# A change to a kernel

A Trainium2 kernel in raw Bass. Each change is traced through the code before it is run; then its result is given, and at the end why.

## The inputs

From the reference program:

~~~python
kernel_name = 'mk_flamingo_gated_d1_seqx_r8_a998d9'
~~~

The reference program's inputs, by name, type and shape:

~~~text
x: float32 [4, 256, 256]
ctx_1024: float32 [4, 256, 128]
g_xattn: float32 [1]
g_ffn: float32 [1]
L0_xattn_in_proj_w: float32 [256, 128]
L0_xattn_conv_w: float32 [256, 4]
L0_xattn_conv_b: float32 [256]
L0_xattn_x_proj_w: float32 [40, 256]
L0_xattn_dt_proj_w: float32 [256, 8]
L0_xattn_dt_proj_b: float32 [256]
L0_xattn_A_log: float32 [256, 16]
L0_xattn_D: float32 [256]
L0_ffn_gate_w: float32 [256, 8]
L0_ffn_w0: float32 [8, 256, 512]
L0_ffn_w1: float32 [8, 256, 512]
L0_ffn_wo: float32 [8, 512, 256]
L0_ffn_decoder_segment_ids: int32 [4, 256]
L0_ffn_decoder_positions: int32 [4, 256]
~~~

## The kernel

This version passes the check below. Parts that the changes do not touch are left out, as marked.

~~~python
from contextlib import ExitStack
import numpy as np
import concourse.bass as bass
from concourse import mybir
F32 = mybir.dt.float32
F32R = mybir.dt.float32r
I32 = mybir.dt.int32
U32 = mybir.dt.uint32
ALU = mybir.AluOpType
ACT = mybir.ActivationFunctionType
AX_X = mybir.AxisListType.X
P = 128
B, L, DX = 4, 256, 256
DM, DI, DS, DC, DR = 128, 256, 16, 4, 8
E, MH, TOPK = 8, 512, 2
TOK = B * L
NBLK = TOK // P
NQ = 2
QB = B // NQ
QT = QB * L
QBLK = QT // P
CH = P // DS
GRP = 64
NG = DI // GRP
TPG = GRP // CH
TPH = 2 * TPG
SLOTS = (TOK * TOPK - E) // P + E
EPS = 1e-5
PE_POST = (5, 14, 3, 7, 11)
GATE_AT = (20, 36, 52)
RESIDUAL_AT, NORM_AT, XNT_AT, LGT_AT, BEST_AT, PLACE_AT = 40, 46, 50, 54, 58, 62
ROOT_AT = 42
LEAD = 4
AHEAD = 2
RING = 4
def build(nc, x, ctx_1024, g_xattn, g_ffn, in_proj_w, conv_w, conv_b, x_proj_w, dt_proj_w, dt_proj_b,
          A_log, D, gate_w, w0, w1, wo, out):
    stack = ExitStack()
    with stack:
        def sb(name, shape, dt=F32):
            return stack.enter_context(nc.sbuf_tensor(name, shape, dt))
        def sem(name):
            return stack.enter_context(nc.semaphore(name))
        W0 = sb("W0", [P, E, 2, MH])
        W1 = sb("W1", [P, E, 2, MH])
        WO = sb("WO", [P, E, 4, DX])
        early = WO[:, :, :, :].rearrange("p e k n -> p (e k n)")
        taken = [0]
        def early_part(n):
            taken[0] += n
            return early[:, taken[0] - n:taken[0]]
        ctx_sb = early_part(NBLK * DM).rearrange("p (t d) -> p t d", t=NBLK)
        ctxT = early_part(B * (L + DC - 1)).rearrange("p (b l) -> p b l", b=B)
        tapw = early_part(2 * DC * DM).rearrange("p (h k d) -> p h k d", h=2, k=DC)
        tapwT = early_part(2 * DC * P).rearrange("p (h k e) -> p h k e", h=2, k=DC)
        sp_relu, sp_ln, sp_rest = ([early_part(QT) for h in range(2)] for _ in range(3))
        inw = early_part(2 * DM).rearrange("p (h d) -> p h d", h=2)
        assert taken[0] <= E * 4 * DX
        d_parts = sb("d_parts", [P, NQ * NG, QT], F32R)
        du_parts = sb("du_parts", [P, NQ * NG, QT], F32R)
        B_rep = sb("B_rep", [P, NQ, QT])
        C_rep = sb("C_rep", [P, NQ, QT])
        dA = sb("dA", [P, 2, QT])
        states = sb("states", [P, RING, QT])
        early_two, late_two = states[:, 0:2, :], states[:, 2:4, :]
# ... lines 66 to 73 left out
        before = sb("before", [P, P])
        Aneg = sb("Aneg", [P, NQ * NG * TPG])
        Aexp = sb("Aexp", [P, NG * TPG])
# ... lines 77 to 85 left out
        cols = sb("cols", [P, 3, 2])
# ... lines 87 to 132 left out
        eden = sb("eden", [P, NBLK])
        wts = sb("wts", [P, TOPK, NBLK])
        spread_f = hC[:, :, :].rearrange("p i t -> p (i t)")
        sp_exp = [dA[:, h, :] for h in range(2)]
        xn = u[:, :, :, :].rearrange("p q h t -> p (q h t)").rearrange("p (t d) -> p t d", t=NBLK)
        silu_g, hid, hidT, xio = dA, early_two, late_two, hC
        x_tile = [xio[:, i, 0:DX] for i in range(2)]
        xT_tile = [xio[:, i, DX:2 * DX].rearrange("p (k t) -> p k t", k=2) for i in range(2)]
        y_tile = [B_rep[:, 0, i * DX:(i + 1) * DX] for i in range(2)]
        dt_lo = xnT[0:DR, :, :]
        got = [zs, xn]
        PD = [stack.enter_context(nc.psum_tensor(f"PD{i}", [P, 512], F32)) for i in range(2)]
        PU = [stack.enter_context(nc.psum_tensor(f"PU{i}", [P, 512], F32)) for i in range(2)]
        PY = stack.enter_context(nc.psum_tensor("PY", [P, 2, QT], F32))
        PZ = [stack.enter_context(nc.psum_tensor(f"PZ{i}", [P, 512], F32)) for i in range(2)]
        bank = [PD[0][:, :], PD[1][:, :], PU[0][:, :], PU[1][:, :], PY[:, 0, :], PY[:, 1, :], PZ[0][:, :], PZ[1][:, :]]
        delta, du = ([t[:, h, :] for h in range(2)] for t in (early_two, late_two))
        xprojT_ps = [bank[3][:, h * 64:h * 64 + DR + 2 * DS] for h in range(2)]
        dtwT_ps = [bank[3][0:DR, (h + 1) * P:(h + 2) * P] for h in range(2)]
        A_ps = bank[3][:, 3 * P:3 * P + NG * TPG]
        cols_ps = bank[3][:, 3 * P + NG * TPG:3 * P + NG * TPG + 6]
        CONV = [bank[i] for i in (0, 1, 2, 4)]
        DT = [bank[i][0:DR, :] for i in (5, 1)]
        BC = [[bank[6], bank[0]], [bank[5], bank[6]]]
        DRAW = [bank[i] for i in (3, 7, 2, 4)]
        x_slots = nc.dram_tensor("x_slots", [E * TOK, DX], F32, kind="Internal").ap()
        y_slots = nc.dram_tensor("y_slots", [SLOTS * P, DX], F32, kind="Internal").ap()
        ld = {n: sem("ld_" + n) for n in ("ctx", "inw", "convw", "small", "x", "gates", "w")}
        consts = sem("consts")
        tapw_ok, ctxT_ps, ctxT_ok, tapT_ps, tapT_ok = map(sem, ("tapw_ok", "ctxT_ps", "ctxT_ok", "tapT_ps", "tapT_ok"))
        smallT_ps, small_ok, Aexp_ok, Aneg_ok, spread_ok = map(sem, ("smallT_ps", "small_ok", "Aexp_ok", "Aneg_ok", "spread_ok"))
        tanh_ok, stats_ok, std_ok, rstd_ok, zs_ok = map(sem, ("tanh_ok", "stats_ok", "std_ok", "rstd_ok", "zs_ok"))
        conv_ps, u_ok, dt_ps, dt_ok, bc_ps, bc_ok, draw_ps, sp_raw, sp_exp_ok, sp_ln_ok, sp_dve, delta_ok, du_ok = map(
            sem, ("conv_ps", "u_ok", "dt_ps", "dt_ok", "bc_ps", "bc_ok", "draw_ps", "sp_raw", "sp_exp_ok", "sp_ln_ok",
                  "sp_dve", "delta_ok", "du_ok"))
        skip_ok, gz_ok, turned_ps = sem("skip_ok"), sem("gz_ok"), sem("turned_ps")
        dhi_ok, duhi_ok, dlo_ok, dulo_ok = map(sem, ("dhi_ok", "duhi_ok", "dlo_ok", "dulo_ok"))
        d_spread, du_spread, exp_done, dbu_done, scan_done, hc_done, y_done = map(
            sem, ("d_spread", "du_spread", "exp_done", "dbu_done", "scan_done", "hc_done", "y_done"))
        zero_ok, zeroed = sem("zero_ok"), sem("zeroed")
# ... lines 173 to 183 left out
        comb = [sem("comb0"), sem("comb1")]
        stored = sem("stored")
        block = stack.enter_context(nc.Block())
        @block.sync
        def _(sp):
            sp.dma_start(ctx_sb, ctx_1024.rearrange("b (r p) d -> p (b r) d", p=P)).then_inc(ld["ctx"], 16)
            sp.dma_start(inw, in_proj_w.rearrange("(h p) d -> p h d", p=P)).then_inc(ld["inw"], 16)
            sp.dma_start(convw[:, :, :], conv_w.rearrange("(h p) k -> p h k", p=P)).then_inc(ld["convw"], 16)
            sp.dma_start(xs[:, :, :], x.rearrange("b (r p) d -> p (b r) d", p=P)).then_inc(ld["x"], 16)
            sp.wait_ge(ld["small"], 16 * 7)
            sp.wait_ge(ld["x"], 16)
            for e in range(E):
                sp.dma_start(W0[:, e, :, :], w0[e].rearrange("(k p) m -> p k m", p=P)).then_inc(ld["w"], 16)
                sp.dma_start(W1[:, e, :, :], w1[e].rearrange("(k p) m -> p k m", p=P)).then_inc(ld["w"], 16)
            sp.wait_ge(zero_ok, 1)
            for e in range(E):
                sp.dma_start(x_slots[e * TOK:(e + 1) * TOK, :].rearrange("(t p) d -> p t d", p=P),
                             zero[:, :].rearrange("p (o d) -> p o d", o=1).to_broadcast((P, NBLK, DX))).then_inc(zeroed, 16)
            sp.wait_ge(delta_ok, 2 * NQ)
            sp.wait_ge(conv_ps, 4)
            for e in range(E):
                sp.dma_start(WO[:, e, :, :], wo[e].rearrange("(k p) n -> p k n", p=P)).then_inc(ld["w"], 16)
            sp.wait_ge(scattered, 16 * TOPK * NBLK)
            def slot_in(s, i):
                tile = sp.value_load(slot_tab[0:1, 1, bass.ds(s, 1)], min_val=0, max_val=E * NBLK - 1)
                sp.dma_start(x_tile[i], x_slots[bass.ds(tile * P, P), :]).then_inc(x_in[i], 16)
            sp.wait_ge(slots_ok, 1)
            slot_in(0, 0)
            slot_in(1, 1)
            with sp.Fori(0, (SLOTS - 3) // 2) as t:
                for i in range(2):
                    sp.wait_ge(xT_ps, 2 * t + i + 1)
                    slot_in(2 * t + i + 2, i)
            sp.wait_ge(xT_ps, SLOTS - 2)
            slot_in(SLOTS - 1, (SLOTS - 1) % 2)
            for i in range(NBLK):
                sp.wait_ge(comb[1], i + 1)
                sp.dma_start(out[i // 2, (i % 2) * P:(i % 2 + 1) * P, :], xs[:, i, :]).then_inc(stored, 16)
            sp.wait_ge(stored, 16 * NBLK)
        @block.gpsimd
        def _(pool):
# ... lines 225 to 251 left out
            pool.affine_select(out=sum16[:, :, :], in_=sum16[:, :, :], compare_op=ALU.is_ge, fill=0.0, base=DS - 1,
                               pattern=[[-DS * CH, TPH], [DS, P]], channel_multiplier=-1).then_inc(consts, 1)
            pool.wait_ge(smallT_ps, 1)
            pool.memset(zero[:, :], 0.0).then_inc(zero_ok, 1)
            pool.sem_inc(hc_done, RING)
            for q in range(NQ):
                pool.wait_ge(bc_ok, 2 * q + 2)
                with pool.Fori(q * TPH // 2, (q + 1) * TPH // 2) as t:
                    for i in range(RING):
                        n = RING * t + i
                        pool.wait_ge(scan_done, n + 1 + AHEAD)
                        pool.wait_ge(y_done, n + 1)
                        pool.tensor_tensor(hC[:, i % 2, :], states[:, i, :], C_rep[:, q, :],
                                           ALU.mult).then_inc(hc_done, 1)
            pool.wait_ge(zeroed, 16 * E)
            for q in range(NQ):
                pool.wait_ge(xn_ok, (q + 1) * QBLK)
                pool.wait_ge(pos_ok, q + 1)
# ... lines 270 to 283 left out
        def _(act):
# ... lines 285 to 300 left out
            def silu_u(c):
                act.wait_ge(conv_ps, c + 1)
                act.activation(u[:, c // 2, c % 2, :], CONV[c], ACT.Silu, bias=cols[:, 0, c % 2:c % 2 + 1]).then_inc(u_ok, 1)
            def silu_z(i):
                act.activation(zs[:, i, :], xs[:, i, :], ACT.Silu, bias=nmr[:, i:i + 1],
                               scale=rstd[:, 0, i:i + 1]).then_inc(zs_ok, 1)
# ... lines 307 to 311 left out
                silu_u(c)
            for i in range(NBLK - 2, NBLK):
                silu_z(i)
            act.wait_ge(smallT_ps, 1)
            act.activation(Aexp[:, :], A_ps, ACT.Exp).then_inc(Aexp_ok, 1)
            for q in range(NQ):
                if q:
                    act.wait_ge(delta_ok, 2)
                for h in range(2):
                    act.wait_ge(draw_ps, 2 * q + h + 1)
                    act.activation(sp_relu[h], DRAW[2 * q + h], ACT.Relu, bias=cols[:, 1, h:h + 1]).then_inc(sp_raw, 1)
                    act.activation(sp_exp[h], DRAW[2 * q + h], ACT.Abs, bias=cols[:, 1, h:h + 1]).then_inc(sp_raw, 1)
                for h in range(2):
                    act.wait_ge(sp_raw, 4 * q + 2 * h + 2)
                    act.activation(sp_exp[h], sp_exp[h], ACT.Exp, scale=-1.0).then_inc(sp_exp_ok, 1)
                for h in range(2):
                    act.wait_ge(sp_exp_ok, 2 * q + h + 1)
                    act.activation(sp_ln[h], sp_exp[h], ACT.Ln, bias=1.0).then_inc(sp_ln_ok, 1)
                for h in range(2):
                    c = 2 * q + h
                    for parts, src, ready, done in ((d_parts, delta[h], delta_ok, dhi_ok), (du_parts, du[h], du_ok, duhi_ok)):
                        act.wait_ge(ready, c + 1)
                        for k in range(2):
                            rows = slice(GRP * k, GRP * (k + 1))
                            act.activation(parts[rows, q * NG + 2 * h + k, :], src[rows, :], ACT.Copy).then_inc(done, 1)
            act.wait_ge(Aneg_ok, 2)
            act.sem_inc(exp_done, AHEAD)
            def decay(at, end):
                with act.Fori(at // 2, end // 2) as t:
                    for i in range(2):
                        n = 2 * t + i
                        act.wait_ge(d_spread, n + 1)
                        act.wait_ge(scan_done, n + 1)
                        act.activation(dA[:, i, :].rearrange("p (b l) -> p b l", b=QB)[:, :, 1:L],
                                       PD[i][:, :].rearrange("p (b l) -> p b l", b=QB)[:, :, 1:L],
                                       ACT.Exp, scale=Aneg[:, bass.ds(n, 1)]).then_inc(exp_done, 1)
            def root(q):
                act.wait_ge(stats2_ok, (q + 1) * (2 * QBLK + 1))
                act.activation(std[:, 1, q * QBLK:(q + 1) * QBLK], vare[:, 1, q * QBLK:(q + 1) * QBLK], ACT.Sqrt).then_inc(std2_ok, 1)
            def exp_table():
                act.activation(Aexp[0:1, 0:1], tg[0:1, 0:1], ACT.Exp).then_inc(table_ok, 1)
            exp_table()
            decay(0, ROOT_AT)
            root(0)
            act.wait_ge(table_ok, 1)
            exp_table()
# ... lines 358 to 398 left out
        def _(pe):
# ... lines 400 to 412 left out
            pe.transpose(cols_ps, vec_rows[:, :], ident[0:6, 0:6])
            pe.transpose(A_ps, Alog_sb[:, :], ident[0:NG * TPG, 0:NG * TPG]).then_inc(smallT_ps, 1)
            pe.wait_ge(ctxT_ok, 3)
            for c in range(2 * NQ):
                q, h = divmod(c, 2)
                pe.wait_ge(tapT_ok, h + 1)
                for k in range(DC):
# ... lines 420 to 422 left out
            def of_u(w, dest, q, done):
                for h in range(2):
                    mm = pe.matmul(dest, w[h], u[:, q, h, :], start=(h == 0), stop=(h == 1))
                mm.then_inc(done, 1)
            w_dt = [xprojT_dt[:, h, :] for h in range(2)]
            w_B, w_C = ([w[:, h, :, :].rearrange("p c n -> p (c n)") for h in range(2)] for w in (xprojT_B, xprojT_C))
            pe.wait_ge(small_ok, 5)
            pe.wait_ge(Aexp_ok, 1)
            for q in range(NQ):
                pe.wait_ge(u_ok, 2 * q + 2)
                if q:
                    pe.wait_ge(u_ok, 4)
                of_u(w_dt, DT[q], q, dt_ps)
                if q:
                    pe.wait_ge(dt_ok, 1)
                of_u(w_B, BC[q][0], q, bc_ps)
                pe.wait_ge(dt_ok, q + 1)
                for h in range(2):
                    pe.matmul(DRAW[2 * q + h], dtwT[:, h, :], dt_lo[:, q, :], start=True, stop=True).then_inc(draw_ps, 1)
                if q:
                    pe.wait_ge(bc_ok, 1)
                of_u(w_C, BC[q][1], q, bc_ps)
            def spread_tile(g, j, n):
                pe.wait_ge(exp_done, n + 1)
                pe.matmul(PD[j % 2][:, :], spread[:, j, :], d_parts[:, bass.ds(g, 1), :].rearrange("p o t -> p (o t)"),
                          start=True, stop=True).then_inc(d_spread, 1)
                pe.wait_ge(dbu_done, n + 1)
                pe.matmul(PU[j % 2][:, :], spread[:, j, :], du_parts[:, bass.ds(g, 1), :].rearrange("p o t -> p (o t)"),
                          start=True, stop=True).then_inc(du_spread, 1)
            def sum_states(h, j, n):
                pe.wait_ge(hc_done, n + 1 + RING)
                pe.matmul(PY[:, bass.ds(h, 1), :].rearrange("p o t -> p (o t)"), sum16[:, j, :], hC[:, j % 2, :],
                          start=(j == 0), stop=(j == TPH - 1)).then_inc(y_done, 1)
            def half(q, it, last=False, hooks={}):
                if q:
                    pe.wait_ge(gz_ok, it - 1)
                for j in range(TPH):
                    n = it * TPH + j
                    if j + LEAD < TPH or not last:
                        spread_tile(it * 2 + (j + LEAD) // TPG, (j + LEAD) % TPG, n + LEAD)
                    sum_states(it - 2 * q, j, n)
                    if j in hooks:
                        hooks[j]()
            def turn_gz(q):
                pe.wait_ge(gz_ok, 2 * q + 2)
                if q:
                    pe.wait_ge(rank_out, 1)
                for r in range(QB):
                    for l in range(2):
                        for h in range(2):
                            mm = pe.transpose(PZ[r][:, l * DX + h * P:l * DX + (h + 1) * P],
                                              zs[:, q * QBLK + 2 * r + h, l * P:(l + 1) * P], ident[:, :])
                    mm.then_inc(turned_ps, 1)
            def turn_xn(q):
                pe.wait_ge(xn_ok, (q + 1) * QBLK)
                for k in range(2):
                    for r in range(QBLK):
                        mm = pe.transpose(PZ[k][:, r * P:(r + 1) * P], xn[:, q * QBLK + r, k * P:(k + 1) * P], ident[:, :])
                    mm.then_inc(xnT_ps, 1)
            def router(q):
                pe.wait_ge(xnT_ok, 2 * q + 2)
                for k in range(2):
                    mm = pe.matmul(PZ[0][0:E, :], gate_sb[:, k, :], xnT[:, k, :], start=(k == 0), stop=(k == 1))
                mm.then_inc(lgT_ps, 1)
            def turn_logits(q):
                pe.wait_ge(lgT_ok, q + 1)
                for r in range(QBLK):
                    mm = pe.transpose(PZ[1][:, r * E:(r + 1) * E], lgT[:, r * P:(r + 1) * P], ident[0:E, 0:E])
                mm.then_inc(logit_ps, 1)
            def ranks(q):
                pe.wait_ge(mask_ok, q + 1)
                m = mask[:, q, :, :].rearrange("p t e -> p (t e)")
                pe.matmul(PZ[0][:, 0:QBLK * E], before[:, :], m, start=True, stop=True)
                pe.matmul(PZ[0][:, 64:64 + QBLK * E], ones[:, :], m, start=True, stop=True).then_inc(rank_ps, 1)
            pe.wait_ge(dlo_ok, 4 * NQ)
            pe.wait_ge(dulo_ok, 4 * NQ)
            pe.wait_ge(dhi_ok, 4 * NQ)
            pe.wait_ge(duhi_ok, 4 * NQ)
            pe.wait_ge(spread_ok, 1)
            pe.wait_ge(bc_ok, 2 * NQ)
            pe.wait_ge(consts, 18)
            pe.sem_inc(y_done, AHEAD)
            for j in range(LEAD):
                spread_tile(0, j, j)
            with pe.Fori(0, 2) as it:
                half(0, it)
            half(1, 2, hooks={PE_POST[0]: lambda: turn_gz(0), PE_POST[1]: lambda: turn_xn(0)})
            half(1, 3, last=True, hooks={PE_POST[2]: lambda: router(0), PE_POST[3]: lambda: turn_logits(0),
                                         PE_POST[4]: lambda: ranks(0)})
# ... lines 512 to 535 left out
            def up(s, i, expert):
                if not (isinstance(s, int) and s < 2):
                    pe.wait_ge(hid_ok, s - 1)
                product(W1, bank[2:4], i, expert, u_ps)
# ... lines 540 to 554 left out
            def expert_of(s):
                return pe.value_load(slot_tab[0:1, 0, bass.ds(s, 1)], min_val=0, max_val=E - 1)
# ... lines 557 to 581 left out
        def _(dve):
# ... lines 583 to 593 left out
            for h in range(2):
                dve.tensor_copy(xprojT_dt[:, h, :], xprojT_ps[h][:, 0:DR])
                for n, w in enumerate((xprojT_B, xprojT_C)):
                    src = xprojT_ps[h][:, DR + n * DS:DR + (n + 1) * DS].rearrange("p (o n) -> p o n", o=1).to_broadcast((P, CH, DS))
                    dve.tensor_copy(w[:, h, :, :], src).then_inc(small_ok, 1)
            dve.tensor_copy(dtwT[:, :, :].rearrange("r h e -> r (h e)"), bank[3][0:DR, P:3 * P]).then_inc(small_ok, 1)
            dve.wait_ge(ld["x"], 16)
            for i in range(NBLK):
                dve.bn_stats(stats[:, 0, i, :], xs[:, i, :]).then_inc(stats_ok, 1)
            for i in range(NBLK):
# ... lines 604 to 610 left out
            dve.scalar_tensor_tensor(out=nmr[:, :], in0=mv[:, 0, :, 0], scalar=-1.0, in1=rstd[:, 0, :],
                                     op0=ALU.mult, op1=ALU.mult).then_inc(rstd_ok, 1)
            dve.wait_ge(consts, 5)
            dve.tensor_copy(spread[:, :, :].rearrange("p j m -> p (j m)"), spread_f).then_inc(spread_ok, 1)
            dve.wait_ge(Aexp_ok, 1)
            for k in range(NQ):
                dve.tensor_scalar(Aneg[:, k * NG * TPG:(k + 1) * NG * TPG], Aexp[:, :], -1.0, None, ALU.mult).then_inc(Aneg_ok, 1)
            def dt_out(q):
                dve.wait_ge(dt_ps, q + 1)
                dve.tensor_copy(dt_lo[:, q, :], DT[q]).then_inc(dt_ok, 1)
            def bc_out(q, n):
                dve.wait_ge(bc_ps, 2 * q + n + 1)
                dve.tensor_copy((B_rep, C_rep)[n][:, q, :], BC[q][n]).then_inc(bc_ok, 1)
            def log_terms(q):
                for h in range(2):
                    dve.wait_ge(sp_exp_ok, 2 * q + h + 1)
                    dve.tensor_scalar(sp_rest[h], sp_exp[h], 1.0, None, ALU.add).then_inc(sp_dve, 1)
                for h in range(2):
                    dve.wait_ge(sp_dve, 6 * q + h + 1)
                    dve.scalar_tensor_tensor(out=sp_rest[h], in0=sp_rest[h], scalar=1.0, in1=sp_exp[h],
                                             op0=ALU.subtract, op1=ALU.subtract).then_inc(sp_dve, 1)
                for h in range(2):
                    dve.wait_ge(sp_dve, 6 * q + h + 3)
                    dve.wait_ge(sp_ln_ok, 2 * q + h + 1)
                    dve.tensor_tensor(sp_rest[h], sp_ln[h], sp_rest[h], ALU.subtract).then_inc(sp_dve, 1)
                    if q:
                        dve.wait_ge(dhi_ok, 4)
                        dve.wait_ge(duhi_ok, 4)
                        dve.wait_ge(dlo_ok, 4)
                        dve.wait_ge(dulo_ok, 4)
                    dve.wait_ge(sp_dve, 6 * q + h + 5)
                    dve.tensor_tensor(delta[h], sp_rest[h], sp_relu[h], ALU.add).then_inc(delta_ok, 1)
                    dve.wait_ge(delta_ok, 2 * q + h + 1)
                    dve.tensor_tensor(du[h], delta[h], u[:, q, h, :], ALU.mult).then_inc(du_ok, 1)
                for h in range(2):
                    c = 2 * q + h
                    dve.wait_ge(du_ok, c + 1)
                    for parts, src, ready, done in ((d_parts, delta[h], dhi_ok, dlo_ok), (du_parts, du[h], duhi_ok, dulo_ok)):
                        for k in range(2):
                            rows, other = slice(GRP * k, GRP * (k + 1)), slice(GRP * (1 - k), GRP * (2 - k))
                            dve.wait_ge(ready, 2 * c + k + 1)
                            dve.tensor_tensor(parts[other, q * NG + 2 * h + k, :], src[rows, :],
                                              parts[rows, q * NG + 2 * h + k, :], ALU.subtract).then_inc(done, 1)
            dt_out(0)
            bc_out(0, 0)
            bc_out(0, 1)
            dt_out(1)
            log_terms(0)
            bc_out(1, 0)
            bc_out(1, 1)
            log_terms(1)
            dve.wait_ge(sp_ln_ok, 4)
            dve.wait_ge(sp_dve, 12)
            dve.memset(dA[:, :, :].rearrange("p i (b l) -> p (i b) l", b=QB)[:, :, 0:1], 0.0).then_inc(scan_done, AHEAD)
            def drive(q, j, n):
                dve.wait_ge(du_spread, n + 1)
                dve.wait_ge(hc_done, n + 1)
                dve.tensor_tensor(states[:, j, :], PU[j % 2][:, :], B_rep[:, q, :], ALU.mult).then_inc(dbu_done, 1)
            def scan(j, n):
# ... lines 670 to 673 left out
            def drive_and_scan(q, j, n):
                if q < NQ:
                    drive(q, (j + 1) % RING, n + 1)
                scan(j, n)
# ... lines 678 to 687 left out
            def run(q, at, *work):
                for after, do in work:
                    at = tiles_to(q, at, after)
                    do()
                tiles_to(q, at, (q + 1) * 2 * TPH)
            def gated(q, h, it):
                dve.wait_ge(y_done, AHEAD + (it + 1) * TPH)
                if it:
                    dve.wait_ge(gz_ok, it)
                yb = PY[:, bass.ds(h, 1), :].rearrange("p o t -> p (o t)")
                uh = u[:, q, bass.ds(h, 1), :].rearrange("p o t -> p (o t)")
                dve.scalar_tensor_tensor(out=skip[:, :], in0=uh, scalar=cols[:, 2, bass.ds(h, 1)], in1=yb,
                                         op0=ALU.mult, op1=ALU.add).then_inc(skip_ok, 1)
                dve.wait_ge(skip_ok, it + 1)
                zh = zs[:, :, :].rearrange("p (r h) l -> p h r l", h=2)[:, bass.ds(h, 1), 2 * q:2 * q + 2, :].rearrange("p o r l -> p (o r) l")
                dve.tensor_tensor(zh, skip[:, :].rearrange("p (r l) -> p r l", r=QB), zh, ALU.mult).then_inc(gz_ok, 1)
            def residual(q):
                for r in range(QB):
                    b = q * QB + r
                    dve.wait_ge(turned_ps, b + 1)
                    xb = xs[:, 2 * b:2 * b + 2, :].rearrange("p t d -> p (t d)")
                    dve.scalar_tensor_tensor(out=xb, in0=PZ[r][:, :], scalar=tg[:, 0:1], in1=xb,
                                             op0=ALU.mult, op1=ALU.add).then_inc(x2_ok, 1)
                base = q * (2 * QBLK + 1)
                for r in range(QBLK):
                    dve.wait_ge(x2_ok, q * QB + r // 2 + 1)
                    dve.bn_stats(stats[:, 1, q * QBLK + r, :], xs[:, q * QBLK + r, :]).then_inc(stats2_ok, 1)
                for r in range(QBLK):
                    dve.wait_ge(stats2_ok, base + QBLK + r)
                    dve.bn_aggr(mv[:, 1, q * QBLK + r, :], stats[:, 1, q * QBLK + r, :]).then_inc(stats2_ok, 1)
                dve.wait_ge(stats2_ok, base + 2 * QBLK)
                cut = slice(q * QBLK, (q + 1) * QBLK)
                dve.tensor_scalar(vare[:, 1, cut], mv[:, 1, cut, 1], EPS, None, ALU.add).then_inc(stats2_ok, 1)
            def normed(q):
                cut = slice(q * QBLK, (q + 1) * QBLK)
                dve.wait_ge(std2_ok, q + 1)
                dve.reciprocal(rstd[:, 1, cut], std[:, 1, cut]).then_inc(rstd2_ok, 1)
                dve.wait_ge(rstd2_ok, q + 1)
                for r in range(QBLK):
                    i = q * QBLK + r
                    dve.tensor_scalar(xn[:, i, :], xs[:, i, :], mv[:, 1, i, 0:1], rstd[:, 1, i:i + 1],
                                      ALU.subtract, ALU.mult).then_inc(xn_ok, 1)
            def xnT_out(q):
                for k in range(2):
                    dve.wait_ge(xnT_ps, 2 * q + k + 1)
                    dve.tensor_copy(xnT[:, k, :], PZ[k][:, :]).then_inc(xnT_ok, 1)
            def lgT_out(q):
                dve.wait_ge(lgT_ps, q + 1)
                dve.wait_ge(gz_ok, 3 + q)
                dve.tensor_copy(lgT[:, :], PZ[0][0:E, :]).then_inc(lgT_ok, 1)
# ... lines 738 to 742 left out
            def best_two(q):
                cut = slice(q * QBLK, (q + 1) * QBLK)
                dve.wait_ge(logit_ps, q + 1)
                link(dve.tensor_copy(logits[:, cut, :].rearrange("p t e -> p (t e)"), PZ[1][:, 0:QBLK * E]))
                for r in range(QBLK):
                    ins = dve.max(top[:, q * QBLK + r, :], logits[:, q * QBLK + r, :])
                    if r < QBLK - 1:
                        ins.then_inc(route, 1)
                        steps[0] += 1
                link(ins)
                for r in range(QBLK):
                    ins = dve.max_index(topi[:, q * QBLK + r, :], top[:, q * QBLK + r, :], logits[:, q * QBLK + r, :])
                    if r < QBLK - 1:
                        ins.then_inc(route, 1)
                        steps[0] += 1
                link(ins)
                link(dve.tensor_copy(topf[:, cut, :], topi[:, cut, 0:TOPK]))
                for k in range(TOPK):
                    ins = dve.tensor_tensor(hot[:, q, k, :, :], iota_e[:, :, :], topf[:, cut, k:k + 1].to_broadcast((P, QBLK, E)), ALU.is_equal)
                    if k == 0:
                        ins.then_inc(route, 1)
                        steps[0] += 1
                link(ins)
                dve.tensor_tensor(mask[:, q, :, :], hot[:, q, 0, :, :], hot[:, q, 1, :, :], ALU.add).then_inc(mask_ok, 1)
            def rows_of(q, start, dest, done):
                pv = place[:, q, :, :]
                link(dve.tensor_tensor(pv, rank[:, q, :, :], start, ALU.add))
                for k in range(TOPK):
                    ins = dve.tensor_tensor(place_hot[:, q, k, :, :], hot[:, q, k, :, :], pv, ALU.mult)
                    if k == 0:
                        ins.then_inc(route, 1)
                        steps[0] += 1
                link(ins)
                link(dve.tensor_reduce(pos_f[:, q, :, :].rearrange("p k t -> p (k t)"),
                                       place_hot[:, q, :, :, :].rearrange("p k t e -> p (k t) e"), AX_X, ALU.add))
                dve.tensor_copy(dest[:, q, :, :], pos_f[:, q, :, :]).then_inc(done, 1)
            def places(q):
                dve.wait_ge(rank_ps, q + 1)
                dve.wait_ge(consts, 18)
                sums = blocksum[:, q, :, :]
                dve.tensor_copy(rank[:, q, :, :].rearrange("p t e -> p (t e)"), PZ[0][:, 0:QBLK * E]).then_inc(rank_out, 1)
                dve.wait_ge(rank_out, 2 * q + 1)
                dve.tensor_copy(sums, PZ[0][:, 64:64 + QBLK * E].rearrange("p (t e) -> p e t", e=E)).then_inc(rank_out, 1)
                dve.wait_ge(rank_out, 2 * q + 2)
                link(dve.tensor_tensor_scan(upto[:, q, :, :].rearrange("p e t -> p (e t)"), carry[:, :, :].rearrange("p e t -> p (e t)"),
                                            sums.rearrange("p e t -> p (e t)"), 0.0, ALU.mult, ALU.add))
                if q == 0:
                    link(dve.tensor_copy(count[:, 0, :], upto[:, 0, :, QBLK - 1]))
                else:
                    link(dve.tensor_tensor(count[:, 1, :], upto[:, 1, :, QBLK - 1], count[:, 0, :], ALU.add))
                link(dve.tensor_tensor(upto[:, q, :, :], upto[:, q, :, :], sums, ALU.subtract))
                link(dve.tensor_tensor(rank[:, q, :, :], rank[:, q, :, :], upto[:, q, :, :].rearrange("p e t -> p t e"), ALU.add))
                if q:
                    link(dve.tensor_tensor(rank[:, q, :, :], rank[:, q, :, :],
                                           count[:, 0, :].rearrange("p (o e) -> p o e", o=1).to_broadcast((P, QBLK, E)), ALU.add))
                rows_of(q, region[:, :, :], pos, pos_ok)
            dve.sem_inc(dbu_done, AHEAD)
            drive(0, 0, 0)
            run(0, 0, (GATE_AT[0], lambda: gated(0, 0, 0)))
            run(1, 2 * TPH, (GATE_AT[1], lambda: gated(0, 1, 1)), (RESIDUAL_AT, lambda: residual(0)), (NORM_AT, lambda: normed(0)),
                (XNT_AT, lambda: xnT_out(0)), (GATE_AT[2], lambda: gated(1, 0, 2)), (LGT_AT, lambda: lgT_out(0)),
                (BEST_AT, lambda: best_two(0)), (PLACE_AT, lambda: places(0)))
# ... lines 805 to 864 left out
INPUTS = ("x", "ctx_1024", "g_xattn", "g_ffn", "L0_xattn_in_proj_w", "L0_xattn_conv_w", "L0_xattn_conv_b",
          "L0_xattn_x_proj_w", "L0_xattn_dt_proj_w", "L0_xattn_dt_proj_b", "L0_xattn_A_log", "L0_xattn_D",
          "L0_ffn_gate_w", "L0_ffn_w0", "L0_ffn_w1", "L0_ffn_wo")
def kernel(**inputs):
# ... lines 869 to 872 left out
    for name in INPUTS:
        a = np.ascontiguousarray(inputs[name])
        arrays["in_" + name] = a
        args.append(nc.dram_tensor("in_" + name, a.shape, mybir.dt.from_np(a.dtype), kind="ExternalInput").ap())
    out = nc.dram_tensor("out", (B, L, DX), F32, kind="ExternalOutput").ap()
# ... lines 878 to 881 left out
~~~

## The check

Each version is built for the chip and then run in the instruction-level simulator with its race detector on. The run must end, and the outputs must be finite and agree with the reference within bounds. A version can fail by a data race, a semaphore race, a deadlock, NaN or inf, wrong values, a read of memory that it has not written, or a refusal by the build. The simulator fills memory that was never written with NaN and refuses most reads of bytes that still belong to an earlier tile. The race detector takes semaphore waits and drains, with what follows from them, as order. Queue order serves between TensorE's matmuls and transposes, except in the row-tile case below; on another engine it does not order a compute instruction's write after an earlier compute instruction's read, whatever the distance. It also counts as data races, when nothing orders them, two engines on one PSUM bank and 32-partition quadrant, reads included; two matmuls from different row tiles of one tiling mode into one bank and quadrant; and two Pool instructions in which different Q7 cores both read or both write the same 16 partitions, the cores being counted from each operand's start partition. A wait on an engine's compute instruction covers its earlier compute instructions. Most reads of SBUF or PSUM bytes last written under another tensor's name are refused, padding included.

## Change 1, to the kernel above

~~~diff
--- before.py
+++ after.py
@@ -31,6 +31,9 @@
 RESIDUAL_AT, NORM_AT, XNT_AT, LGT_AT, BEST_AT, PLACE_AT = 40, 46, 50, 54, 58, 62
 ROOT_AT = 42
 LEAD = 4
+ACT_UPPER = [(2 * (c - 2) * 2 + m // 2 * 2 + 2, c, m) for c in (2, 3) for m in range(4)]
+POOL_LOWER = [(4, (2, 0)), (8, (2, 2)), (16, (3, 0)), (20, (3, 2))]
+DVE_LOWER = [[(6, (2, 1)), (12, (2, 3)), (16, (3, 1))], [(24, (3, 3))]]
 AHEAD = 2
 RING = 4
 def build(nc, x, ctx_1024, g_xattn, g_ffn, in_proj_w, conv_w, conv_b, x_proj_w, dt_proj_w, dt_proj_b,
@@ -54,6 +57,9 @@
         tapw = early_part(2 * DC * DM).rearrange("p (h k d) -> p h k d", h=2, k=DC)
         tapwT = early_part(2 * DC * P).rearrange("p (h k e) -> p h k e", h=2, k=DC)
         sp_relu, sp_ln, sp_rest = ([early_part(QT) for h in range(2)] for _ in range(3))
+        flat = lambda t: t.rearrange("p a b -> p (a b)")
+        for terms, buf in ((sp_relu, flat(ctx_sb)), (sp_ln, tapw.rearrange("p h k d -> p (h k d)")), (sp_rest, flat(ctxT))):
+            terms += [buf[:, h * QT:(h + 1) * QT] for h in range(2)]
         inw = early_part(2 * DM).rearrange("p (h d) -> p h d", h=2)
         assert taken[0] <= E * 4 * DX
         d_parts = sb("d_parts", [P, NQ * NG, QT], F32R)
@@ -133,7 +139,8 @@
         eden = sb("eden", [P, NBLK])
         wts = sb("wts", [P, TOPK, NBLK])
         spread_f = hC[:, :, :].rearrange("p i t -> p (i t)")
-        sp_exp = [dA[:, h, :] for h in range(2)]
+        sp_exp = [dA[:, h, :] for h in range(2)] + [tapwT[:, h, :, :].rearrange("p k e -> p (k e)") for h in range(2)]
+        delta, du = sp_rest, sp_ln
         xn = u[:, :, :, :].rearrange("p q h t -> p (q h t)").rearrange("p (t d) -> p t d", t=NBLK)
         silu_g, hid, hidT, xio = dA, early_two, late_two, hC
         x_tile = [xio[:, i, 0:DX] for i in range(2)]
@@ -146,7 +153,6 @@
         PY = stack.enter_context(nc.psum_tensor("PY", [P, 2, QT], F32))
         PZ = [stack.enter_context(nc.psum_tensor(f"PZ{i}", [P, 512], F32)) for i in range(2)]
         bank = [PD[0][:, :], PD[1][:, :], PU[0][:, :], PU[1][:, :], PY[:, 0, :], PY[:, 1, :], PZ[0][:, :], PZ[1][:, :]]
-        delta, du = ([t[:, h, :] for h in range(2)] for t in (early_two, late_two))
         xprojT_ps = [bank[3][:, h * 64:h * 64 + DR + 2 * DS] for h in range(2)]
         dtwT_ps = [bank[3][0:DR, (h + 1) * P:(h + 2) * P] for h in range(2)]
         A_ps = bank[3][:, 3 * P:3 * P + NG * TPG]
@@ -160,13 +166,15 @@
         ld = {n: sem("ld_" + n) for n in ("ctx", "inw", "convw", "small", "x", "gates", "w")}
         consts = sem("consts")
         tapw_ok, ctxT_ps, ctxT_ok, tapT_ps, tapT_ok = map(sem, ("tapw_ok", "ctxT_ps", "ctxT_ok", "tapT_ps", "tapT_ok"))
-        smallT_ps, small_ok, Aexp_ok, Aneg_ok, spread_ok = map(sem, ("smallT_ps", "small_ok", "Aexp_ok", "Aneg_ok", "spread_ok"))
+        smallT_ps, small_ok, Alog_ok, Aexp_ok, Aneg_ok, spread_ok = map(sem, ("smallT_ps", "small_ok", "Alog_ok", "Aexp_ok", "Aneg_ok", "spread_ok"))
         tanh_ok, stats_ok, std_ok, rstd_ok, zs_ok = map(sem, ("tanh_ok", "stats_ok", "std_ok", "rstd_ok", "zs_ok"))
-        conv_ps, u_ok, dt_ps, dt_ok, bc_ps, bc_ok, draw_ps, sp_raw, sp_exp_ok, sp_ln_ok, sp_dve, delta_ok, du_ok = map(
-            sem, ("conv_ps", "u_ok", "dt_ps", "dt_ok", "bc_ps", "bc_ok", "draw_ps", "sp_raw", "sp_exp_ok", "sp_ln_ok",
-                  "sp_dve", "delta_ok", "du_ok"))
+        conv_ps, u_ok, dt_ps, dt_ok, bc_ps, draw_ps, abs_ok, relu_ok, sp_exp_ok, sp_ln_ok, one_plus, rest_ok, base_ok = map(
+            sem, ("conv_ps", "u_ok", "dt_ps", "dt_ok", "bc_ps", "draw_ps", "abs_ok", "relu_ok", "sp_exp_ok", "sp_ln_ok",
+                  "one_plus", "rest_ok", "base_ok"))
+        bc_ok = [sem("bc_ok0"), sem("bc_ok1")]
+        delta_ok, du_ok, hi_ok, dve_lo = ([sem(f"{n}{c}") for c in range(2 * NQ)] for n in ("delta_ok", "du_ok", "hi_ok", "dve_lo"))
+        pool_lo = sem("pool_lo")
         skip_ok, gz_ok, turned_ps = sem("skip_ok"), sem("gz_ok"), sem("turned_ps")
-        dhi_ok, duhi_ok, dlo_ok, dulo_ok = map(sem, ("dhi_ok", "duhi_ok", "dlo_ok", "dulo_ok"))
         d_spread, du_spread, exp_done, dbu_done, scan_done, hc_done, y_done = map(
             sem, ("d_spread", "du_spread", "exp_done", "dbu_done", "scan_done", "hc_done", "y_done"))
         zero_ok, zeroed = sem("zero_ok"), sem("zeroed")
@@ -184,6 +192,25 @@
         comb = [sem("comb0"), sem("comb1")]
         stored = sem("stored")
         block = stack.enter_context(nc.Block())
+        def part_of(c, m):
+            k = m % 2
+            return (d_parts, du_parts)[m // 2][:, 2 * c + k, :], (delta, du)[m // 2][c], k
+        def upper(eng, copy, c, m):
+            parts, src, k = part_of(c, m)
+            rows = slice(GRP * k, GRP * (k + 1))
+            eng.wait_ge((delta_ok, du_ok)[m // 2][c], 1)
+            copy(parts[rows, :], src[rows, :]).then_inc(hi_ok[c], 1)
+        def lower(eng, c, m, done):
+            parts, src, k = part_of(c, m)
+            rows, other = slice(GRP * k, GRP * (k + 1)), slice(GRP * (1 - k), GRP * (2 - k))
+            eng.wait_ge(hi_ok[c], m + 1)
+            eng.tensor_tensor(parts[other, :], src[rows, :], parts[rows, :], ALU.subtract).then_inc(done, 1)
+        def delta_and_du(eng, c):
+            eng.wait_ge(sp_ln_ok, c + 1)
+            eng.wait_ge(base_ok, c + 1)
+            eng.tensor_tensor(delta[c], sp_ln[c], sp_rest[c], ALU.add).then_inc(delta_ok[c], 1)
+            eng.wait_ge(delta_ok[c], 1)
+            eng.tensor_tensor(du[c], delta[c], u[:, c // 2, c % 2, :], ALU.mult).then_inc(du_ok[c], 1)
         @block.sync
         def _(sp):
             sp.dma_start(ctx_sb, ctx_1024.rearrange("b (r p) d -> p (b r) d", p=P)).then_inc(ld["ctx"], 16)
@@ -199,8 +226,9 @@
             for e in range(E):
                 sp.dma_start(x_slots[e * TOK:(e + 1) * TOK, :].rearrange("(t p) d -> p t d", p=P),
                              zero[:, :].rearrange("p (o d) -> p o d", o=1).to_broadcast((P, NBLK, DX))).then_inc(zeroed, 16)
-            sp.wait_ge(delta_ok, 2 * NQ)
-            sp.wait_ge(conv_ps, 4)
+            sp.wait_ge(pool_lo, 2 * 2 * NQ)
+            for c in range(2 * NQ):
+                sp.wait_ge(dve_lo[c], 2)
             for e in range(E):
                 sp.dma_start(WO[:, e, :, :], wo[e].rearrange("(k p) n -> p k n", p=P)).then_inc(ld["w"], 16)
             sp.wait_ge(scattered, 16 * TOPK * NBLK)
@@ -253,16 +281,36 @@
                                pattern=[[-DS * CH, TPH], [DS, P]], channel_multiplier=-1).then_inc(consts, 1)
             pool.wait_ge(smallT_ps, 1)
             pool.memset(zero[:, :], 0.0).then_inc(zero_ok, 1)
+            for c in range(2 * NQ):
+                pool.wait_ge(relu_ok, c + 1)
+                pool.wait_ge(rest_ok, c + 1)
+                pool.tensor_tensor(sp_rest[c], sp_relu[c], sp_rest[c], ALU.subtract).then_inc(base_ok, 1)
+            delta_and_du(pool, 1)
+            pool.wait_ge(du_ok[1], 1)
+            for c in range(2):
+                for m in range(2):
+                    lower(pool, c, m, pool_lo)
+                    pool.wait_ge(pool_lo, 2 * c + m + 1)
+            delta_and_du(pool, 2)
             pool.sem_inc(hc_done, RING)
-            for q in range(NQ):
-                pool.wait_ge(bc_ok, 2 * q + 2)
-                with pool.Fori(q * TPH // 2, (q + 1) * TPH // 2) as t:
+            def times_C(q, at, end):
+                pool.wait_ge(bc_ok[q], 2)
+                with pool.Fori(0, (end - at) // RING) as t:
                     for i in range(RING):
-                        n = RING * t + i
+                        n = RING * t + (at + i)
                         pool.wait_ge(scan_done, n + 1 + AHEAD)
                         pool.wait_ge(y_done, n + 1)
                         pool.tensor_tensor(hC[:, i % 2, :], states[:, i, :], C_rep[:, q, :],
                                            ALU.mult).then_inc(hc_done, 1)
+            at = 0
+            for k, (after, (c, m)) in enumerate(POOL_LOWER):
+                times_C(0, at, after)
+                pool.wait_ge(hc_done, RING + after)
+                lower(pool, c, m, pool_lo)
+                pool.wait_ge(pool_lo, 4 + k + 1)
+                at = after
+            times_C(0, at, 2 * TPH)
+            times_C(1, 2 * TPH, 4 * TPH)
             pool.wait_ge(zeroed, 16 * E)
             for q in range(NQ):
                 pool.wait_ge(xn_ok, (q + 1) * QBLK)
@@ -312,28 +360,24 @@
                 silu_u(c)
             for i in range(NBLK - 2, NBLK):
                 silu_z(i)
-            act.wait_ge(smallT_ps, 1)
-            act.activation(Aexp[:, :], A_ps, ACT.Exp).then_inc(Aexp_ok, 1)
+            act.wait_ge(Alog_ok, 1)
+            act.activation(Aexp[:, :], Aexp[:, :], ACT.Exp).then_inc(Aexp_ok, 1)
             for q in range(NQ):
-                if q:
-                    act.wait_ge(delta_ok, 2)
-                for h in range(2):
-                    act.wait_ge(draw_ps, 2 * q + h + 1)
-                    act.activation(sp_relu[h], DRAW[2 * q + h], ACT.Relu, bias=cols[:, 1, h:h + 1]).then_inc(sp_raw, 1)
-                    act.activation(sp_exp[h], DRAW[2 * q + h], ACT.Abs, bias=cols[:, 1, h:h + 1]).then_inc(sp_raw, 1)
-                for h in range(2):
-                    act.wait_ge(sp_raw, 4 * q + 2 * h + 2)
-                    act.activation(sp_exp[h], sp_exp[h], ACT.Exp, scale=-1.0).then_inc(sp_exp_ok, 1)
-                for h in range(2):
-                    act.wait_ge(sp_exp_ok, 2 * q + h + 1)
-                    act.activation(sp_ln[h], sp_exp[h], ACT.Ln, bias=1.0).then_inc(sp_ln_ok, 1)
-                for h in range(2):
-                    c = 2 * q + h
-                    for parts, src, ready, done in ((d_parts, delta[h], delta_ok, dhi_ok), (du_parts, du[h], du_ok, duhi_ok)):
-                        act.wait_ge(ready, c + 1)
-                        for k in range(2):
-                            rows = slice(GRP * k, GRP * (k + 1))
-                            act.activation(parts[rows, q * NG + 2 * h + k, :], src[rows, :], ACT.Copy).then_inc(done, 1)
+                for c in (2 * q, 2 * q + 1):
+                    act.wait_ge(draw_ps, c + 1)
+                    act.activation(sp_exp[c], DRAW[c], ACT.Abs, bias=cols[:, 1, c % 2:c % 2 + 1]).then_inc(abs_ok, 1)
+                for c in (2 * q, 2 * q + 1):
+                    act.wait_ge(abs_ok, c + 1)
+                    act.activation(sp_exp[c], sp_exp[c], ACT.Exp, scale=-1.0).then_inc(sp_exp_ok, 1)
+            for c in range(2 * NQ):
+                act.wait_ge(sp_exp_ok, c + 1)
+                act.activation(sp_ln[c], sp_exp[c], ACT.Ln, bias=1.0).then_inc(sp_ln_ok, 1)
+            act_copy = lambda out, in_: act.activation(out, in_, ACT.Copy)
+            for n, rep in enumerate((B_rep, C_rep)):
+                act.wait_ge(bc_ps, 3 + n)
+                act_copy(rep[:, 1, :], BC[1][n]).then_inc(bc_ok[1], 1)
+            for m in range(4):
+                upper(act, act_copy, 1, m)
             act.wait_ge(Aneg_ok, 2)
             act.sem_inc(exp_done, AHEAD)
             def decay(at, end):
@@ -351,7 +395,13 @@
             def exp_table():
                 act.activation(Aexp[0:1, 0:1], tg[0:1, 0:1], ACT.Exp).then_inc(table_ok, 1)
             exp_table()
-            decay(0, ROOT_AT)
+            at = 0
+            for after, c, m in ACT_UPPER:
+                if after > at:
+                    decay(at, after)
+                    at = after
+                upper(act, act_copy, c, m)
+            decay(at, ROOT_AT)
             root(0)
             act.wait_ge(table_ok, 1)
             exp_table()
@@ -413,7 +463,7 @@
             pe.transpose(cols_ps, vec_rows[:, :], ident[0:6, 0:6])
             pe.transpose(A_ps, Alog_sb[:, :], ident[0:NG * TPG, 0:NG * TPG]).then_inc(smallT_ps, 1)
             pe.wait_ge(ctxT_ok, 3)
-            for c in range(2 * NQ):
+            def conv(c):
                 q, h = divmod(c, 2)
                 pe.wait_ge(tapT_ok, h + 1)
                 for k in range(DC):
@@ -426,22 +476,26 @@
                 mm.then_inc(done, 1)
             w_dt = [xprojT_dt[:, h, :] for h in range(2)]
             w_B, w_C = ([w[:, h, :, :].rearrange("p c n -> p (c n)") for h in range(2)] for w in (xprojT_B, xprojT_C))
-            pe.wait_ge(small_ok, 5)
-            pe.wait_ge(Aexp_ok, 1)
-            for q in range(NQ):
-                pe.wait_ge(u_ok, 2 * q + 2)
-                if q:
-                    pe.wait_ge(u_ok, 4)
-                of_u(w_dt, DT[q], q, dt_ps)
-                if q:
-                    pe.wait_ge(dt_ok, 1)
-                of_u(w_B, BC[q][0], q, bc_ps)
+            def delta_raw(q):
                 pe.wait_ge(dt_ok, q + 1)
                 for h in range(2):
                     pe.matmul(DRAW[2 * q + h], dtwT[:, h, :], dt_lo[:, q, :], start=True, stop=True).then_inc(draw_ps, 1)
-                if q:
-                    pe.wait_ge(bc_ok, 1)
-                of_u(w_C, BC[q][1], q, bc_ps)
+            for c in range(3):
+                conv(c)
+            pe.wait_ge(small_ok, 5)
+            pe.wait_ge(u_ok, 2)
+            of_u(w_dt, DT[0], 0, dt_ps)
+            conv(3)
+            pe.wait_ge(Alog_ok, 1)
+            delta_raw(0)
+            pe.wait_ge(u_ok, 4)
+            of_u(w_dt, DT[1], 1, dt_ps)
+            of_u(w_B, BC[0][0], 0, bc_ps)
+            delta_raw(1)
+            of_u(w_C, BC[0][1], 0, bc_ps)
+            of_u(w_B, BC[1][0], 1, bc_ps)
+            pe.wait_ge(bc_ok[0], 1)
+            of_u(w_C, BC[1][1], 1, bc_ps)
             def spread_tile(g, j, n):
                 pe.wait_ge(exp_done, n + 1)
                 pe.matmul(PD[j % 2][:, :], spread[:, j, :], d_parts[:, bass.ds(g, 1), :].rearrange("p o t -> p (o t)"),
@@ -494,18 +548,22 @@
                 m = mask[:, q, :, :].rearrange("p t e -> p (t e)")
                 pe.matmul(PZ[0][:, 0:QBLK * E], before[:, :], m, start=True, stop=True)
                 pe.matmul(PZ[0][:, 64:64 + QBLK * E], ones[:, :], m, start=True, stop=True).then_inc(rank_ps, 1)
-            pe.wait_ge(dlo_ok, 4 * NQ)
-            pe.wait_ge(dulo_ok, 4 * NQ)
-            pe.wait_ge(dhi_ok, 4 * NQ)
-            pe.wait_ge(duhi_ok, 4 * NQ)
             pe.wait_ge(spread_ok, 1)
-            pe.wait_ge(bc_ok, 2 * NQ)
+            pe.wait_ge(relu_ok, 4)
+            pe.wait_ge(bc_ok[0], 2)
+            pe.wait_ge(bc_ok[1], 2)
             pe.wait_ge(consts, 18)
             pe.sem_inc(y_done, AHEAD)
+            def parts_of(c):
+                pe.wait_ge(hi_ok[c], 4)
+                pe.wait_ge(pool_lo, 2 * (c + 1))
+                pe.wait_ge(dve_lo[c], 2)
+            parts_of(0)
             for j in range(LEAD):
                 spread_tile(0, j, j)
-            with pe.Fori(0, 2) as it:
-                half(0, it)
+            due = TPH - LEAD - 1
+            half(0, 0, hooks={due: lambda: parts_of(1)})
+            half(0, 1, hooks={due: lambda: (parts_of(2), parts_of(3))})
             half(1, 2, hooks={PE_POST[0]: lambda: turn_gz(0), PE_POST[1]: lambda: turn_xn(0)})
             half(1, 3, last=True, hooks={PE_POST[2]: lambda: router(0), PE_POST[3]: lambda: turn_logits(0),
                                          PE_POST[4]: lambda: ranks(0)})
@@ -597,6 +655,7 @@
                     src = xprojT_ps[h][:, DR + n * DS:DR + (n + 1) * DS].rearrange("p (o n) -> p o n", o=1).to_broadcast((P, CH, DS))
                     dve.tensor_copy(w[:, h, :, :], src).then_inc(small_ok, 1)
             dve.tensor_copy(dtwT[:, :, :].rearrange("r h e -> r (h e)"), bank[3][0:DR, P:3 * P]).then_inc(small_ok, 1)
+            dve.tensor_copy(Aexp[:, :], A_ps).then_inc(Alog_ok, 1)
             dve.wait_ge(ld["x"], 16)
             for i in range(NBLK):
                 dve.bn_stats(stats[:, 0, i, :], xs[:, i, :]).then_inc(stats_ok, 1)
@@ -612,55 +671,45 @@
                                      op0=ALU.mult, op1=ALU.mult).then_inc(rstd_ok, 1)
             dve.wait_ge(consts, 5)
             dve.tensor_copy(spread[:, :, :].rearrange("p j m -> p (j m)"), spread_f).then_inc(spread_ok, 1)
+            def dt_out(q):
+                dve.wait_ge(dt_ps, q + 1)
+                dve.tensor_copy(dt_lo[:, q, :], DT[q]).then_inc(dt_ok, 1)
+            def bc_out(n):
+                dve.wait_ge(bc_ps, n + 1)
+                dve.tensor_copy((B_rep, C_rep)[n][:, 0, :], BC[0][n]).then_inc(bc_ok[0], 1)
+            def relu(c):
+                dve.wait_ge(abs_ok, c + 1)
+                dve.tensor_scalar(sp_relu[c], DRAW[c], cols[:, 1, c % 2:c % 2 + 1], 0.0, ALU.add, ALU.max).then_inc(relu_ok, 1)
+            def rounding(q):
+                for c in (2 * q, 2 * q + 1):
+                    dve.wait_ge(sp_exp_ok, c + 1)
+                    dve.tensor_scalar(sp_rest[c], sp_exp[c], 1.0, None, ALU.add).then_inc(one_plus, 1)
+                for c in (2 * q, 2 * q + 1):
+                    dve.wait_ge(one_plus, c + 1)
+                    dve.scalar_tensor_tensor(out=sp_rest[c], in0=sp_rest[c], scalar=1.0, in1=sp_exp[c],
+                                             op0=ALU.subtract, op1=ALU.subtract).then_inc(rest_ok, 1)
+            dt_out(0)
+            relu(0)
+            relu(1)
+            dt_out(1)
             dve.wait_ge(Aexp_ok, 1)
             for k in range(NQ):
                 dve.tensor_scalar(Aneg[:, k * NG * TPG:(k + 1) * NG * TPG], Aexp[:, :], -1.0, None, ALU.mult).then_inc(Aneg_ok, 1)
-            def dt_out(q):
-                dve.wait_ge(dt_ps, q + 1)
-                dve.tensor_copy(dt_lo[:, q, :], DT[q]).then_inc(dt_ok, 1)
-            def bc_out(q, n):
-                dve.wait_ge(bc_ps, 2 * q + n + 1)
-                dve.tensor_copy((B_rep, C_rep)[n][:, q, :], BC[q][n]).then_inc(bc_ok, 1)
-            def log_terms(q):
-                for h in range(2):
-                    dve.wait_ge(sp_exp_ok, 2 * q + h + 1)
-                    dve.tensor_scalar(sp_rest[h], sp_exp[h], 1.0, None, ALU.add).then_inc(sp_dve, 1)
-                for h in range(2):
-                    dve.wait_ge(sp_dve, 6 * q + h + 1)
-                    dve.scalar_tensor_tensor(out=sp_rest[h], in0=sp_rest[h], scalar=1.0, in1=sp_exp[h],
-                                             op0=ALU.subtract, op1=ALU.subtract).then_inc(sp_dve, 1)
-                for h in range(2):
-                    dve.wait_ge(sp_dve, 6 * q + h + 3)
-                    dve.wait_ge(sp_ln_ok, 2 * q + h + 1)
-                    dve.tensor_tensor(sp_rest[h], sp_ln[h], sp_rest[h], ALU.subtract).then_inc(sp_dve, 1)
-                    if q:
-                        dve.wait_ge(dhi_ok, 4)
-                        dve.wait_ge(duhi_ok, 4)
-                        dve.wait_ge(dlo_ok, 4)
-                        dve.wait_ge(dulo_ok, 4)
-                    dve.wait_ge(sp_dve, 6 * q + h + 5)
-                    dve.tensor_tensor(delta[h], sp_rest[h], sp_relu[h], ALU.add).then_inc(delta_ok, 1)
-                    dve.wait_ge(delta_ok, 2 * q + h + 1)
-                    dve.tensor_tensor(du[h], delta[h], u[:, q, h, :], ALU.mult).then_inc(du_ok, 1)
-                for h in range(2):
-                    c = 2 * q + h
-                    dve.wait_ge(du_ok, c + 1)
-                    for parts, src, ready, done in ((d_parts, delta[h], dhi_ok, dlo_ok), (du_parts, du[h], duhi_ok, dulo_ok)):
-                        for k in range(2):
-                            rows, other = slice(GRP * k, GRP * (k + 1)), slice(GRP * (1 - k), GRP * (2 - k))
-                            dve.wait_ge(ready, 2 * c + k + 1)
-                            dve.tensor_tensor(parts[other, q * NG + 2 * h + k, :], src[rows, :],
-                                              parts[rows, q * NG + 2 * h + k, :], ALU.subtract).then_inc(done, 1)
-            dt_out(0)
-            bc_out(0, 0)
-            bc_out(0, 1)
-            dt_out(1)
-            log_terms(0)
-            bc_out(1, 0)
-            bc_out(1, 1)
-            log_terms(1)
+            rounding(0)
+            bc_out(0)
+            relu(2)
+            relu(3)
+            rounding(1)
+            delta_and_du(dve, 0)
+            for m in range(4):
+                upper(dve, dve.tensor_copy, 0, m)
+            bc_out(1)
+            for c in range(2):
+                for m in range(2, 4):
+                    lower(dve, c, m, dve_lo[c])
+            delta_and_du(dve, 3)
             dve.wait_ge(sp_ln_ok, 4)
-            dve.wait_ge(sp_dve, 12)
+            dve.wait_ge(rest_ok, 4)
             dve.memset(dA[:, :, :].rearrange("p i (b l) -> p (i b) l", b=QB)[:, :, 0:1], 0.0).then_inc(scan_done, AHEAD)
             def drive(q, j, n):
                 dve.wait_ge(du_spread, n + 1)
@@ -798,7 +847,9 @@
                 rows_of(q, region[:, :, :], pos, pos_ok)
             dve.sem_inc(dbu_done, AHEAD)
             drive(0, 0, 0)
-            run(0, 0, (GATE_AT[0], lambda: gated(0, 0, 0)))
+            run(0, 0, *[(after, lambda c=c, m=m: lower(dve, c, m, dve_lo[c])) for after, (c, m) in DVE_LOWER[0]],
+                (GATE_AT[0], lambda: gated(0, 0, 0)),
+                *[(after, lambda c=c, m=m: lower(dve, c, m, dve_lo[c])) for after, (c, m) in DVE_LOWER[1]])
             run(1, 2 * TPH, (GATE_AT[1], lambda: gated(0, 1, 1)), (RESIDUAL_AT, lambda: residual(0)), (NORM_AT, lambda: normed(0)),
                 (XNT_AT, lambda: xnT_out(0)), (GATE_AT[2], lambda: gated(1, 0, 2)), (LGT_AT, lambda: lgT_out(0)),
                 (BEST_AT, lambda: best_two(0)), (PLACE_AT, lambda: places(0)))
~~~

### Trace

1. The hunks, in order.
   - Constants: `ACT_UPPER`, `POOL_LOWER`, `DVE_LOWER` schedules.
   - Early buffers: `sp_relu`, `sp_ln`, `sp_rest` grow to four entries over `ctx_sb`, `tapw`, `ctxT`.
   - `sp_exp` gains two halves of `tapwT`; `delta, du` move from `states` to `sp_rest`, `sp_ln`.
   - Semaphores: `Alog_ok`, `abs_ok`, `relu_ok`, `one_plus`, `rest_ok`, `base_ok`, paired `bc_ok`, per-chunk `delta_ok`, `du_ok`, `hi_ok`, `dve_lo`, and `pool_lo`.
   - Helpers `upper`, `lower`, `delta_and_du`.
   - SP: new waits before the WO load.
   - Pool: base terms, chunks 1 and 2, low parts between `times_C` pieces.
   - ACT: Exp in place on `Aexp`, Abs/Exp/Ln for four chunks, q=1 B/C copies, uppers between decays.
   - PE: conv split, reordered projections, `parts_of`, two halves unrolled.
   - DVE: A copy, ReLU, rounding, chunks 0 and 3, scheduled lowers.

2. Sizes. QT=512. `ctx_sb` has 8·128=1024 columns, `tapw` 2·4·128=1024, `ctxT` 4·259=1036; each holds 2·512. Each `tapwT` half is 4·128=512. `terms += [...]` changes each list in place, so each list has four entries. No SBUF is added, and every view is under the name `WO`.

3. Can chunks 2 and 3 overwrite `ctxT`, `tapwT`, `ctx_sb` or `tapw` while the convolution reads them? PE runs conv 0,1,2, `DT[0]`, conv 3, then `delta_raw(0)`. Abs into `sp_exp[2]` waits `draw_ps` 3, from a matmul after conv 3. ReLU(2) waits `abs_ok` 3, rounding waits `sp_exp_ok` 3, and Ln(2) waits `sp_exp_ok` 3. All descend from that matmul, which covers PE's earlier transposes and convolutions. Closed.

4. PSUM, bank by bank.
   - Bank 3: DVE copies `A_ps`, then `Alog_ok` is waited before `delta_raw(0)`. The cols copy is unprinted, but `u_ok` 2 has passed and silu reads `cols`.
   - Bank 1: `DT[1]` after `u_ok` 4, so silu has read CONV[1].
   - Banks 2 and 4: DRAW[2], DRAW[3] after `u_ok` 4.
   - Bank 0: BC[0][1], also after it.
   - Bank 5: BC[1][0] after `delta_raw(1)` waited `dt_ok` 2.
   - Bank 6: BC[1][1] after `bc_ok[0]` 1, the DVE copy of BC[0][0].
   - ACT and DVE both read DRAW[c]; ReLU waits `abs_ok` c+1, so they do not overlap.
   - Before `spread_tile`, PE waits `relu_ok` 4 and both `bc_ok` at 2, so banks 0 to 7 are free.

5. `bc_ps` counts: order BC00, BC01, BC10, BC11 gives 1,2,3,4. DVE waits 1 and 2, ACT 3 and 4. Each `bc_ok` has a single incrementing engine. DVE's later read of `B_rep` reaches both through `du_spread`, since PE waited them.

6. Startup cycle? DVE: dt 0, ReLU 0,1, dt 1, rounding 0, bc, ReLU 2,3, rounding 1. ReLU 0 needs Abs 0, which needs draw 1, which needs `dt_ok` 1 and `Alog_ok` 1, both earlier on DVE. Draw 3 needs `dt_ok` 2, after ReLU 1, which needs only draws 1 and 2. Silu 3 needs conv 3, after `u_ok` 2. Pool's four bases need `rest_ok` 4, and DVE reaches rounding 1 without Pool's bases. DVE's chunk 0 then needs `base_ok` 1. Its lower(1,2) needs ACT's uppers, which need Pool's `du_ok[1]`, which needs `base_ok` 2 and `sp_ln_ok` 2. ACT first copies BC[1], needing `bc_ok[0]` 1, already past on DVE. No cycle.

7. Arithmetic: `sp_rest` = (1+e), then ((1+e)−1)−e; Pool makes relu−rest; delta = ln + that. The old result was ln−rest+relu, the same sum. du writes `sp_ln[c]` after `delta_ok[c]`, which covers delta's read. Each in-place stage waits its predecessor (`one_plus`, `rest_ok`, `base_ok`).

8. Are Pool lowers races between Q7 cores? With k=0 the inputs start at partition 0 and the output at 64, so cores 0–3 write partitions that cores 4–7 write in full ops. The Trainium skill's GPSIMD page says consecutive Pool instructions are no barrier between cores. Before the first lower stands `pool.wait_ge(du_ok[1], 1)`; after each, `pool_lo` 1,2,3,4. In the scan, `hc_done` RING+after covers all earlier Pool work (after=4: value 8), and then `pool_lo` 5 to 8 follows each. `delta_and_du(pool, 2)` and `times_C` use full tiles with the same cores. The setup ops at lines 225–251 are partly unprinted. Closed for the printed lines.

9. Loops. `times_C` pieces are 0–4, 4–8, 8–16, 16–20, 20–32, 32–64: trips 1,1,2,1,3,8. At at=16, t=0, i=3: n=19, slot 3, hC slot 1, as before; every start is a multiple of 4. ACT_UPPER gives 2,2,4,4,6,6,8,8, so decays run 0–2, 2–4, 4–6, 6–8, 8–42, all even.

10. Part counts. Chunk 0: Pool m=0,1 and DVE m=2,3; chunk 1 the same; chunks 2 and 3: Pool m=0,2, DVE m=1,3. Thus `pool_lo` is 2,4,6,8 by chunk and each `dve_lo` 2, exactly `parts_of`. `hi_ok[c]` rises in m order on one engine, so `m + 1` names the right upper. Slots 2c+k equal the old q·4+2h+k.

11. Does PE read parts too early? With LEAD=4, half 0 at j=12 spreads g=16//8=2, chunk 1; the hook at j=11 precedes it. Half 1 at j=12 spreads g=4, chunk 2; its hook waits chunks 2 and 3. Later g=6,7 are covered.

12. Can that hook hang at n=27? PE has summed state 27, so Pool is past 20, where its last lower stands, and DVE is past tile 24, where (3,3) stands. These need `hi_ok[3]` 3 and 4, made after decay 8 from DVE's `delta_ok[3]` and `du_ok[3]`, issued before the scan. DVE's stops at 6,12,16,24 need uppers placed at 2,4,6,8. `tiles_to` and `scan` are partly unprinted; the passing schedule already stops at 46 and 50, even counts not divisible by four, so 6 alone calls for nothing new.

13. Reuse. The `dA` memset waits `sp_ln_ok` 4 and `rest_ok` 4, covering both readers of `sp_exp[0:2]`. WO loads wait `pool_lo` 8 and every `dve_lo` 2; lower(3,3) waited `hi_ok[3]` 4, so ACT's copies and Ln are included, and PE's convolutions are behind those. `xn` over `u`: Pool's du reads precede `hc_done`, which DVE waits on; DVE's own du(3) returns through ACT's `hi_ok[3]`.

14. Operands. Lower's two inputs start at the same partition on either engine. Pool touches only SBUF. DVE's ReLU has one PSUM tensor and a pointer scalar; `cols` reaches DVE through Abs, which used it. `Aexp` passes DVE→ACT→DVE by `Alog_ok` and `Aexp_ok`, and the later `exp_table` write follows `Aneg_ok` 2. Float32r on Pool is new; the Trainium skill does not say it is refused, and the same output type is written by ACT and DVE.

15. Weighing: no fault was found on the printed lines. The riskiest new access is Pool's shifted low-part write between `times_C` pieces, closed by `pool.wait_ge(hc_done, RING + after)` before and `pool.wait_ge(pool_lo, 4 + k + 1)` after. Residual doubt lies in unprinted setup lines and Pool's float32r operands. The forecast is a pass.

Verdict before the run: it passes the check (chance of passing: 80 in 100).

### Result

The version passed the check.

## Why change 1 passed

A near version failed with a data race:

~~~text
RaceCondition: Serialization hazard (Pool instruction with Q7 core 4 writing SBUF partitions 64-79 then Pool instruction with Q7 core 0 writing SBUF partitions 64-79): the earlier instruction is Pool instruction #30 and engine Pool is only synchronized with Pool instructions through #29 when the current instruction issues; two Q7 cores both reading, or both writing, the same 16 SBUF partitions at the same time can corrupt data and hang the Pool engine (seen on trn2 hardware). Make the Pool engine wait for the earlier instruction's completion before it issues the current one.
Earlier instruction:
[cut]
~~~

From that version to this one (the hunks that bear on the fault; 4 others are left out):

~~~diff
--- before.py
+++ after.py
@@ -173,5 +173,6 @@
                   "one_plus", "rest_ok", "base_ok"))
         bc_ok = [sem("bc_ok0"), sem("bc_ok1")]
-        delta_ok, du_ok, hi_ok, lo_ok = ([sem(f"{n}{c}") for c in range(2 * NQ)] for n in ("delta_ok", "du_ok", "hi_ok", "lo_ok"))
+        delta_ok, du_ok, hi_ok, dve_lo = ([sem(f"{n}{c}") for c in range(2 * NQ)] for n in ("delta_ok", "du_ok", "hi_ok", "dve_lo"))
+        pool_lo = sem("pool_lo")
         skip_ok, gz_ok, turned_ps = sem("skip_ok"), sem("gz_ok"), sem("turned_ps")
         d_spread, du_spread, exp_done, dbu_done, scan_done, hc_done, y_done = map(
@@ -200,9 +201,9 @@
             eng.wait_ge((delta_ok, du_ok)[m // 2][c], 1)
             copy(parts[rows, :], src[rows, :]).then_inc(hi_ok[c], 1)
-        def lower(eng, c, m):
+        def lower(eng, c, m, done):
             parts, src, k = part_of(c, m)
             rows, other = slice(GRP * k, GRP * (k + 1)), slice(GRP * (1 - k), GRP * (2 - k))
             eng.wait_ge(hi_ok[c], m + 1)
-            eng.tensor_tensor(parts[other, :], src[rows, :], parts[rows, :], ALU.subtract).then_inc(lo_ok[c], 1)
+            eng.tensor_tensor(parts[other, :], src[rows, :], parts[rows, :], ALU.subtract).then_inc(done, 1)
         def delta_and_du(eng, c):
             eng.wait_ge(sp_ln_ok, c + 1)
@@ -285,7 +287,9 @@
                 pool.tensor_tensor(sp_rest[c], sp_relu[c], sp_rest[c], ALU.subtract).then_inc(base_ok, 1)
             delta_and_du(pool, 1)
+            pool.wait_ge(du_ok[1], 1)
             for c in range(2):
                 for m in range(2):
-                    lower(pool, c, m)
+                    lower(pool, c, m, pool_lo)
+                    pool.wait_ge(pool_lo, 2 * c + m + 1)
             delta_and_du(pool, 2)
             pool.sem_inc(hc_done, RING)
@@ -300,7 +304,9 @@
                                            ALU.mult).then_inc(hc_done, 1)
             at = 0
-            for after, (c, m) in POOL_LOWER:
+            for k, (after, (c, m)) in enumerate(POOL_LOWER):
                 times_C(0, at, after)
-                lower(pool, c, m)
+                pool.wait_ge(hc_done, RING + after)
+                lower(pool, c, m, pool_lo)
+                pool.wait_ge(pool_lo, 4 + k + 1)
                 at = after
             times_C(0, at, 2 * TPH)
~~~

The riskiest place is Pool's first shifted low-part write. With k=0, `lower` writes `parts[other, :]`, partitions 64–127, from an output that starts at 64, so core 0 writes 64–79. The full-tile instruction just before it, the `du[1]` multiply, starts at partition 0, so core 4 writes 64–79.

The rule comes from the message and the stated check: two Pool instructions in which different Q7 cores write the same 16 partitions need a completion wait between them. The Trainium skill's GPSIMD page likewise says that consecutive Pool instructions are no barrier between cores.

In the near version `lower(pool, c, m)` waited only for `hi_ok[c]`. For chunk 0, DVE raises that without needing `du[1]`. The message says Pool is synchronized through #29 and not #30. That fits the delta add, waited on by `delta_ok[1]`, followed by an unwaited `du[1]`. The message does not name the tensors, so this pair is likely.

The passing version adds `pool.wait_ge(du_ok[1], 1)` before the first lower and a `pool_lo` wait after every Pool lower. In the scan, `pool.wait_ge(hc_done, RING + after)` precedes each one. `pool_lo` is Pool's own count, whereas the old `lo_ok[c]` was raised by Pool and DVE alike. Removing only the scan waits was not run.

On a chip. No chip run of this version is shown, and a pass in the simulator leaves that open.

The trace in hindsight. The forecast was right. Step 8 decided it: it saw that the shifted output changes which cores write partitions 64–127, and closed the pre-scan and scan cases with `du_ok[1]`, `pool_lo` 1 to 4, `hc_done` and `pool_lo` 5 to 8. Step 15 ranked the writes between `times_C` pieces as riskiest, while the near run most likely failed earlier, at the first lower after `du[1]`, which step 8 also covers.

Step 8 left the setup lines open, and step 12 rested on the left-out `tiles_to` and `scan`. The pass settles these for the simulator, and also that the build accepts Pool's `float32r` operands of step 14.

To carry over. When work moved to Pool writes or reads a half-tile whose operand starts at partition 64, check that Pool waits on the completion of its preceding full-tile instruction, and on the shifted one before the next, through a count that tells Pool's own work apart.
